# Single-buffered weight staging and output sums, a deeper product ring, and paired column-sum matmuls

A Trainium2 kernel in raw Bass, reviewed for correctness before it was run.

## The reference

~~~python
import numpy as np
import jax
import jax.numpy as jnp
def _softmax(x, axis=-1):
    return jax.nn.softmax(x, axis=axis)
def _gelu(x):
    return jax.nn.gelu(x, approximate=True)
def _silu(x):
    return jax.nn.silu(x)
def _sigmoid(x):
    return jax.nn.sigmoid(x)
def _layernorm(x, axis=-1, eps=1e-05):
    m = jnp.mean(x, axis=axis, keepdims=True)
    v = jnp.var(x, axis=axis, keepdims=True)
    return (x - m) / jnp.sqrt(v + eps)
def _scatter_add(tgt, idx, src, axis=0):
    return tgt.at[idx].add(src)
def _segment_sum(src, seg, n):
    return jax.ops.segment_sum(src, seg, n)
kernel_name = 'mk_rec_standalone_d1_rec_r8_53cfa7'
def setup_inputs(seed: int=0):
    np.random.seed(seed)
    _w = jnp.asarray
    def _rec_inputs():
        import jax
        import jax.numpy as jnp
        _rk = jax.random.key(seed)
        r_x = -0.000392918 + 0.999932 * jax.random.normal(jax.random.fold_in(_rk, 1), (2048, 32, 64), jnp.float32)
        return r_x
    r_x = _rec_inputs()
    def _L0_rec_setup():
        import jax, jax.numpy as jnp
        import numpy as np
        BATCH = 1024
        NUM_FIELDS = 32
        EMBED_DIM = 64
        NUM_IX = NUM_FIELDS * (NUM_FIELDS - 1) // 2
        key = jax.random.key(seed)
        kx, kk = jax.random.split(key)
        x = jax.random.normal(kx, (BATCH, NUM_FIELDS, EMBED_DIM), dtype=jnp.float32)
        fan = EMBED_DIM + EMBED_DIM
        limit = float(np.sqrt(6.0 / fan))
        kernel = jax.random.uniform(kk, (EMBED_DIM, NUM_IX, EMBED_DIM), dtype=jnp.float32, minval=-limit, maxval=limit)
        return {'x': x, 'kernel': kernel}
    _L0_rec_all = _L0_rec_setup()
    _L0_rec_in = {k: v for k, v in _L0_rec_all.items() if k in ('kernel',)}
    del _L0_rec_all
    return {'r_x': r_x, 'L0_rec_kernel': _L0_rec_in['kernel']}
def reference(r_x, L0_rec_kernel):
    import jax
    import jax.numpy as jnp
    def _L0_rec_ref(x, kernel):
        import jax, jax.numpy as jnp
        import numpy as np
        BATCH = 1024
        NUM_FIELDS = 32
        EMBED_DIM = 64
        NUM_IX = NUM_FIELDS * (NUM_FIELDS - 1) // 2
        num_fields = x.shape[1]
        row, col = np.triu_indices(num_fields, k=1)
        p = x[:, row]
        q = x[:, col]
        out = jnp.einsum('bni,oni,bno->bn', p, kernel, q)
        return out
    y = _L0_rec_ref(r_x, L0_rec_kernel)
    return y
_drawn_inputs = setup_inputs
def setup_inputs(seed=0):
    import zlib
    import numpy as np
    out = dict(_drawn_inputs(seed))
    spreads = {}
    factors = {}
    for name, (base, spread) in spreads.items():
        noise = np.random.default_rng([zlib.crc32(name.encode()), seed]).standard_normal(out[name].shape)
        drawn = base * np.exp(spread * noise) if base else spread * noise
        out[name] = jnp.asarray(drawn.astype(out[name].dtype))
    for name, factor in factors.items():
        out[name] = (out[name] * factor).astype(out[name].dtype)
    return out
~~~

## The kernel before

This version passed the check below.

~~~python
from contextlib import ExitStack
import concourse.bass as bass
from concourse import mybir
BATCH = 2048
FIELDS = 32
E = 64
PAIRS = FIELDS * (FIELDS - 1) // 2
NAT = 4
XT = (FIELDS - NAT) // 2
ROUNDS = XT // 2
SINGLE = XT - 1
TILES = 2 * SINGLE + 1
PLACES = SINGLE
CH = 512
CHUNKS = BATCH // CH
HB = BATCH // 2
BT = BATCH // 128
RW = NAT * E
PIECES = 4
PB = BT // PIECES
CORNER = NAT - 1
BLK = 4 * 128
KRING = 3
TBUF, PBUF = 3, 5
GROUP = SINGLE + 1
SUM_LAG = 2
ROW_LAG = 4
def steps(rows_after, tiles):
    out = []
    for t in tiles:
        out.append(("tile", t))
        out += [("row", r) for r, after in rows_after.items() if t in after]
    return out
EVEN_STEPS = steps({0: (0, 1, 3, 4), 1: (6, 7, 9, 10)}, range(0, SINGLE + 1))
ODD_STEPS = steps({2: (15, 16, 18, 19), 3: (21, 22, 23, 24)}, range(SINGLE + 1, TILES))
UNITS = []
for kind, n in EVEN_STEPS + ODD_STEPS:
    if kind == "tile":
        UNITS += [("tile", n, 0), ("tile", n, 1)]
    else:
        UNITS.append(("row", n, sum(u[:2] == ("row", n) for u in UNITS)))
NU = len(UNITS)
ROW_UNITS = [l for l, u in enumerate(UNITS) if u[0] == "row"]
CORNER_UNITS = CORNER * PIECES
T_OF = [l % TBUF for l in range(NU)]
if NU % TBUF == 1:
    T_OF[-1] = 1
P_OF = [l % PBUF for l in range(NU)]
SLOTS = [("row", 0), ("row", 0), 0, 1, 2, 3, 4, 5, ("row", 1), ("row", 1), 6, 7, 8, 9, 10, 11,
         12, SINGLE, SINGLE, 14, ("row", 2), ("row", 2), 15, 16, 17, 18, 19, 20,
         ("row", 3), ("row", 3), 21, 22, 23, 24, 25, 26]
BLOCKS = len(SLOTS) // 4
def slot_of(tile):
    return SLOTS.index(tile)
def last_unit_of_block(b):
    readers = SLOTS[4 * b:4 * b + 4]
    return max(l for l, u in enumerate(UNITS) if (u[:2] if u[0] == "row" else u[1]) in readers)
def last_unit_of_tile(tile):
    return UNITS.index(("tile", tile, 1))
def user_before(l, buffers):
    for back, units in ((0, range(l - 1, -1, -1)), (1, range(NU - 1, l, -1))):
        for m in units:
            if buffers[m] == buffers[l]:
                return back, m
def second_row(place, j):
    most = j if isinstance(j, int) else ROUNDS - 2
    return 0 if place + most < PLACES else (j + (place + 16 - PLACES)) // 16
def build(nc, x, xn, w, wc, out, out_rows):
    f32, f32r = mybir.dt.float32, mybir.dt.float32r
    ALU, ACT, AX = mybir.AluOpType, mybir.ActivationFunctionType, mybir.AxisListType
    ctx = ExitStack()
    with ctx:
        def sb(name, shape, dt=f32):
            return ctx.enter_context(nc.sbuf_tensor(name, shape, dt))
        def sem(name):
            return ctx.enter_context(nc.semaphore(name))
        xs = sb("xs", [128, XT + 2, BATCH])
        xnat = xs[:, XT:XT + 2, :].rearrange("p a b -> p (a b)").rearrange("p (t n) -> p t n", n=RW)
        stack = sb("stack", [128, 4 * BATCH], f32r)
        kraw = sb("kraw", [128, KRING, BLK])
        khi = sb("khi", [128, KRING, BLK], f32r)
        klo = sb("klo", [128, KRING, BLK], f32r)
        prod = sb("prod", [128, PBUF, HB])
        sums = sb("sums", [128, 2, CH])
        row_sums = sb("row_sums", [128, 2, BT, 2, NAT])
        ones = sb("ones", [128, 64])
        tps = ctx.enter_context(nc.psum_tensor("tps", [128, TBUF, HB], f32))
        rps = ctx.enter_context(nc.psum_tensor("rps", [128, 2, CH], f32))
        first_x = list(range(ROUNDS - 1, XT))
        corner_loaded = [sem("corner_a_half_loaded"), sem("corner_a_loaded"), sem("corner_b_loaded")]
        xnat_loaded = sem("xnat_loaded")
        x_loaded = {k: sem(f"x_loaded_{k}") for k in first_x}
        x_rest_loaded = sem("x_rest_loaded")
        kraw_loaded = [sem(f"kraw_loaded_{n}") for n in range(KRING)]
        ones_zeroed = sem("ones_zeroed")
        ones_ready = sem("ones_ready")
        khi_ready = sem("khi_ready")
        klo_ready = sem("klo_ready")
        xtmp_ready = sem("xtmp_ready")
        xhi_ready = sem("xhi_ready")
        xlo_ready = sem("xlo_ready")
        t_ready = sem("t_ready")
        prod_ready = sem("prod_ready")
        tile_summed = sem("tile_summed")
        halves_added = sem("halves_added")
        row_sums_zeroed = sem("row_sums_zeroed")
        row_reduced = sem("row_reduced")
        sums_copied = sem("sums_copied")
        sums_stored = sem("sums_stored")
        rows_stored = [sem("even_rows_stored"), sem("odd_rows_stored")]
        def units_before(i):
            return NU * i + CORNER_UNITS
        def blocks_before(i):
            return BLOCKS * i + CORNER
        def halves_before(i):
            return 8 * i + 2 * CORNER
        def pieces_before(i):
            return 4 * PIECES * i + CORNER_UNITS
        def row_of(engine, i):
            return ROUNDS - 1 - i if isinstance(i, int) else engine.snap(i * -1 + (ROUNDS - 1))
        block = ctx.enter_context(nc.Block())
        @block.sync
        def _(sp):
            def load_corner(n):
                for top in (0, E):
                    sp.dma_start(kraw[top:top + E, n, :RW], wc[n]).then_inc(kraw_loaded[n], 16)
            def load_block(i, b, first):
                n = b % KRING
                sp.wait_ge(klo_ready, blocks_before(i) + b - KRING + 1)
                for top in (0, E):
                    sp.dma_start(kraw[top:top + E, n, :], w[i, b]).then_inc(kraw_loaded[n], 16)
            def load_x(k):
                sp.dma_start(xs[:, k, :], x[k]).then_inc(x_loaded[k], 16)
            load_corner(0)
            sp.dma_start(xs[:, 0, :HB], x[XT, :, :HB]).then_inc(corner_loaded[0], 16)
            sp.dma_start(xs[:, 0, HB:], x[XT, :, HB:]).then_inc(corner_loaded[1], 16)
            load_corner(1)
            sp.dma_start(xs[0:E, 1, :], x[XT + 1, 0:E, :]).then_inc(corner_loaded[2], 16)
            load_corner(2)
            sp.dma_start(xnat, xn).then_inc(xnat_loaded, 16)
            for k in first_x[:2]:
                load_x(k)
            for b in range(BLOCKS):
                load_block(0, b, True)
                if b < KRING:
                    for k in first_x[2 + 2 * b:4 + 2 * b]:
                        load_x(k)
                elif b - KRING < ROUNDS - 1:
                    sp.wait_ge(xlo_ready, halves_before(0))
                    k = ROUNDS - 2 - (b - KRING)
                    sp.dma_start(xs[:, k, :], x[k]).then_inc(x_rest_loaded, 16)
            with sp.Fori(1, ROUNDS) as i:
                for b in range(BLOCKS):
                    load_block(i, b, False)
        @block.scalar
        def _(act):
            def split_half(k, odd, slot, h):
                src = slice(E * odd, E * odd + E)
                dst = slice(E * (1 - odd), E * (1 - odd) + E)
                at = slot * BATCH + h * HB
                source = xs[src, k, h * HB:(h + 1) * HB]
                nc.scalar.activation(stack[src, at:at + HB], source, ACT.Copy).then_inc(xtmp_ready, 1)
                nc.scalar.activation(stack[dst, at:at + HB], source, ACT.Copy).then_inc(xhi_ready, 1)
            def even_half(i, j, n, h, first):
                if h == 0:
                    if first:
                        act.wait_ge(t_ready, PIECES if n == 0 else CORNER_UNITS)
                        act.wait_ge(x_loaded[ROUNDS + i if n else j], 16)
                    else:
                        act.wait_ge(t_ready, units_before(i - 1) + last_unit_of_tile(SINGLE - 1 + n) + 1)
                split_half(ROUNDS + i if n else j, 0, n, h)
            def odd_half(i, j, n, h):
                if h == 0:
                    act.wait_ge(t_ready, units_before(i))
                split_half(ROUNDS + i if n else j, 1, 2 + n, h)
            def weights(i, b, back=0):
                n = b % KRING
                act.wait_ge(kraw_loaded[n], 32 * (KRING * i + b // KRING + 2))
                if back == "corner":
                    act.wait_ge(t_ready, (b + 1) * PIECES)
                else:
                    act.wait_ge(t_ready, units_before(i - back) + last_unit_of_block((b - KRING) % BLOCKS) + 1)
                nc.scalar.activation(khi[:, n, :], kraw[:, n, :], ACT.Copy).then_inc(khi_ready, 1)
            def store_rows(i, odd):
                act.wait_ge(row_reduced, pieces_before(i) + 2 * PIECES * (odd + 1))
                act.dma_start(out_rows[i, odd], row_sums[:, odd]).then_inc(rows_stored[odd], 16)
            def store_sums(i, odd, first):
                act.wait_ge(tile_summed, TILES * i + (TILES if odd else GROUP))
                if not first:
                    act.wait_ge(sums_stored, 16 * (2 * i + odd))
                nc.scalar.activation(sums[:, odd, :], rps[:, odd, :], ACT.Copy).then_inc(sums_copied, 1)
                act.wait_ge(sums_copied, 2 * i + odd + 1)
                act.dma_start(out[2 * i + odd], sums[:, odd, :]).then_inc(sums_stored, 16)
            def corner():
                for n in range(CORNER):
                    act.wait_ge(kraw_loaded[n], 32)
                    nc.scalar.activation(khi[:, n, :RW], kraw[:, n, :RW], ACT.Copy).then_inc(khi_ready, 1)
                    for h in range(2):
                        act.wait_ge(corner_loaded[2 if n == 2 else max(n, h)], 16)
                        split_half(n // 2, n % 2, (0, 2, 1)[n], h)
            def even_part(i, j, first):
                weights(i, 2, "corner" if first else 1)
                odd_half(i, j, 0, 0)
                if not first:
                    store_sums(i - 1, 1, False)
                    store_rows(i - 1, 1)
                weights(i, 3)
                odd_half(i, j, 0, 1)
                weights(i, 4)
                odd_half(i, j, 1, 0)
                odd_half(i, j, 1, 1)
                weights(i, 5)
            def odd_part(i, following, j, last, first=False):
                weights(i, 6)
                if not last:
                    even_half(following, j, 0, 0, False)
                store_sums(i, 0, first)
                store_rows(i, 0)
                if not last:
                    even_half(following, j, 0, 1, False)
                weights(i, 7)
                weights(i, 8)
                if not last:
                    even_half(following, j, 1, 0, False)
                    even_half(following, j, 1, 1, False)
                    weights(following, 0, 1)
                    weights(following, 1, 1)
            corner()
            for h in range(2):
                even_half(0, ROUNDS - 1, 0, h, True)
                weights(0, h, "corner")
            for h in range(2):
                even_half(0, ROUNDS - 1, 1, h, True)
            act.wait_ge(row_reduced, CORNER_UNITS)
            for odd in range(2):
                act.dma_start(out_rows[ROUNDS, odd], row_sums[:, odd]).then_inc(rows_stored[odd], 16)
            even_part(0, ROUNDS - 1, True)
            act.wait_ge(x_rest_loaded, 16 * (ROUNDS - 1))
            odd_part(0, 1, ROUNDS - 2, False, True)
            even_part(1, ROUNDS - 2, False)
            with act.Fori(2, ROUNDS) as i:
                j = row_of(act, i)
                odd_part(i - 1, i, j, False)
                even_part(i, j, False)
            odd_part(ROUNDS - 1, ROUNDS, None, True)
            store_sums(ROUNDS - 1, 1, False)
            store_rows(ROUNDS - 1, 1)
            act.wait_ge(sums_stored, 16 * 2 * ROUNDS)
            for odd in range(2):
                act.wait_ge(rows_stored[odd], 16 * (ROUNDS + 1))
        @block.gpsimd
        def _(pool):
            nc.gpsimd.memset(row_sums[:, :, :, :, :], 0.0).then_inc(row_sums_zeroed, 1)
            nc.gpsimd.memset(ones[:, :], 0.0).then_inc(ones_zeroed, 1)
            pool.wait_ge(ones_zeroed, 1)
            nc.gpsimd.memset(ones[0:E, 32:33], 1.0).then_inc(ones_ready, 1)
            nc.gpsimd.memset(ones[E:2 * E, 33:34], 1.0).then_inc(ones_ready, 1)
            pool.wait_ge(ones_ready, 2)
            pool.wait_ge(row_sums_zeroed, 1)
            def low_half(k, odd, slot, h, nth):
                src = slice(E * odd, E * odd + E)
                at = slot * BATCH + h * HB
                pool.wait_ge(xtmp_ready, nth)
                nc.gpsimd.tensor_tensor(stack[src, at:at + HB], xs[src, k, h * HB:(h + 1) * HB],
                                        stack[src, at:at + HB].bitcast(f32), ALU.subtract).then_inc(xlo_ready, 1)
            def even_half(i, j, n, h):
                low_half(ROUNDS + i if n else j, 0, n, h, halves_before(i) + 2 * n + h + 1)
            def odd_half(i, j, n, h, blocks, pieces):
                pool.wait_ge(klo_ready, blocks)
                if not (isinstance(pieces, int) and pieces == 0):
                    pool.wait_ge(halves_added, 2 * pieces)
                low_half(ROUNDS + i if n else j, 1, 2 + n, h, halves_before(i) + 4 + 2 * n + h + 1)
                pool.wait_ge(xlo_ready, halves_before(i) + 4 + 2 * n + h + 1)
            def weights(i, b, cols=BLK, nth=None):
                n = b % KRING
                pool.wait_ge(khi_ready, blocks_before(i) + b + 1 if nth is None else nth)
                nc.gpsimd.tensor_tensor(klo[:, n, :cols], kraw[:, n, :cols], khi[:, n, :cols].bitcast(f32),
                                        ALU.subtract).then_inc(klo_ready, 1)
            def piece(i, n):
                l = ROW_UNITS[n]
                v = prod[:, P_OF[l], :].rearrange("p (n o) -> p n o", o=E)
                pool.wait_ge(prod_ready, units_before(i) + l + 1)
                for m, width in enumerate((E // 2, E // 4)):
                    if m:
                        pool.wait_ge(halves_added, 2 * (4 * PIECES * i + n) + 1)
                    nc.gpsimd.tensor_tensor(v[:, :, 0:width], v[:, :, 0:width], v[:, :, width:2 * width],
                                            ALU.add).then_inc(halves_added, 1)
            def even_part(i, j):
                blocks, pieces = blocks_before(i), 4 * PIECES * i
                weights(i, 2)
                piece(i, 0)
                piece(i, 1)
                odd_half(i, j, 0, 0, blocks + 3, pieces + 2)
                piece(i, 2)
                piece(i, 3)
                weights(i, 3)
                odd_half(i, j, 0, 1, blocks + 4, pieces + 4)
                piece(i, 4)
                weights(i, 4)
                piece(i, 5)
                odd_half(i, j, 1, 0, blocks + 5, pieces + 6)
                piece(i, 6)
                piece(i, 7)
                odd_half(i, j, 1, 1, blocks + 5, pieces + 8)
                weights(i, 5)
            def odd_part(i, following, j, last):
                weights(i, 6)
                if not last:
                    even_half(following, j, 0, 0)
                piece(i, 8)
                piece(i, 9)
                if not last:
                    even_half(following, j, 0, 1)
                piece(i, 10)
                weights(i, 7)
                piece(i, 11)
                weights(i, 8)
                if not last:
                    even_half(following, j, 1, 0)
                piece(i, 12)
                piece(i, 13)
                if not last:
                    even_half(following, j, 1, 1)
                    weights(following, 0)
                piece(i, 14)
                piece(i, 15)
                if not last:
                    weights(following, 1)
            for n in range(CORNER):
                weights(0, n, RW, n + 1)
            pool.wait_ge(xlo_ready, halves_before(0))
            even_half(0, ROUNDS - 1, 0, 0)
            weights(0, 0)
            even_half(0, ROUNDS - 1, 0, 1)
            weights(0, 1)
            even_half(0, ROUNDS - 1, 1, 0)
            even_half(0, ROUNDS - 1, 1, 1)
            even_part(0, ROUNDS - 1)
            with pool.Fori(1, ROUNDS) as i:
                j = row_of(pool, i)
                odd_part(i - 1, i, j, False)
                even_part(i, j)
            odd_part(ROUNDS - 1, ROUNDS, None, True)
        @block.tensor
        def _(pe):
            def x_parts(odd, place, j, c):
                at = 2 * odd * BATCH + c * CH + second_row(place, j) * BATCH
                return stack[:, at:at + CH] if isinstance(at, int) else stack[:, bass.ds(at, CH)]
            def tile_half(j, tile, h, buf):
                if tile == SINGLE:
                    terms = [(slot_of(tile), lambda c: stack[:, 2 * BATCH + c * CH:2 * BATCH + (c + 1) * CH]),
                             (slot_of(tile) + 1, lambda c: stack[:, BATCH + c * CH:BATCH + (c + 1) * CH])]
                else:
                    odd = int(tile > SINGLE)
                    terms = [(slot_of(tile), lambda c: x_parts(odd, tile - (SINGLE + 1) * odd, j, c))]
                passes = [(part, slot, x_of) for slot, x_of in terms for part in (khi, klo)]
                for m, (part, slot, x_of) in enumerate(passes):
                    at = slot % 4 * 128
                    for c in range(2):
                        last = nc.tensor.matmul(tps[:, buf, c * CH:(c + 1) * CH],
                                                part[:, slot // 4 % KRING, at:at + 128], x_of(2 * h + c),
                                                start=m == 0, stop=m == len(passes) - 1)
                return last
            def row_piece(stack_slot, ring, piece, buf, skip=0):
                for t in range(PB):
                    first = stack_slot * BATCH + (piece * PB + t) * 128
                    for part in (khi, klo):
                        last = nc.tensor.matmul(tps[:, buf, t * RW + skip * E:(t + 1) * RW],
                                                stack[:, first:first + 128], part[:, ring, skip * E:RW],
                                                start=part is khi, stop=part is klo)
                return last
            def unit(i, j, l, first):
                kind, n, h = UNITS[l]
                back, user = user_before(l, T_OF)
                pe.wait_ge(prod_ready, units_before(i) if first and back else units_before(i - back) + user + 1)
                slot = slot_of(n) if kind == "tile" else SLOTS.index(("row", n))
                if h == 0:
                    last_slot = slot + (n == SINGLE and kind == "tile")
                    pe.wait_ge(klo_ready, blocks_before(i) + last_slot // 4 + 1)
                half = h if kind == "tile" else h * 2 // PIECES
                need = None
                if kind == "row":
                    need = n
                elif n in (0, SINGLE, SINGLE + 1):
                    need = {0: 0, SINGLE: 2, SINGLE + 1: 2}[n]
                elif (n - (SINGLE + 1) * (n > SINGLE)) + ROUNDS - 1 >= PLACES:
                    need = 1 + 2 * (n > SINGLE)
                if need is not None:
                    pe.wait_ge(xhi_ready, halves_before(i) + 2 * need + half + 1)
                    pe.wait_ge(xlo_ready, halves_before(i) + 2 * need + half + 1)
                if kind == "tile":
                    last = tile_half(j, n, h, T_OF[l])
                else:
                    last = row_piece(n, slot // 4 % KRING, h, T_OF[l])
                last.then_inc(t_ready, 1)
            def sum_tile(i, tile, first):
                odd = int(tile > SINGLE)
                place = tile - GROUP * odd
                if place == 0 and not first:
                    pe.wait_ge(sums_copied, 2 * i - 1 + odd)
                l = last_unit_of_tile(tile)
                pe.wait_ge(prod_ready, units_before(i) + l + 1)
                for c in range(CHUNKS):
                    last = nc.tensor.matmul(rps[32 * c:32 * c + 32, odd, :],
                                            ones[:, 32 - 2 * place:64 - 2 * place],
                                            prod[:, P_OF[l - 1 + c // 2], c % 2 * CH:(c % 2 + 1) * CH],
                                            start=place == 0, stop=place == GROUP - 1 - odd)
                last.then_inc(tile_summed, 1)
            def round_(i, j, first):
                for l in range(NU):
                    unit(i, j, l, first)
                    due = l - SUM_LAG
                    if due >= 0 and UNITS[due][0] == "tile" and UNITS[due][2]:
                        sum_tile(i, UNITS[due][1], first)
                    if due < 0 and not first and UNITS[due][0] == "tile" and UNITS[due][2]:
                        sum_tile(i - 1, UNITS[due][1], False)
            for n in range(CORNER_UNITS):
                row, piece = n // PIECES, n % PIECES
                if n >= TBUF:
                    pe.wait_ge(prod_ready, n - TBUF + 1)
                pe.wait_ge(klo_ready, row + 1)
                pe.wait_ge(xhi_ready, 2 * row + piece * 2 // PIECES + 1)
                pe.wait_ge(xlo_ready, 2 * row + piece * 2 // PIECES + 1)
                row_piece((0, 2, 1)[row], row, piece, n % TBUF, row + 1).then_inc(t_ready, 1)
            pe.wait_ge(ones_ready, 2)
            round_(0, ROUNDS - 1, True)
            with pe.Fori(1, ROUNDS) as i:
                j = row_of(pe, i)
                round_(i, j, False)
            sum_tile(ROUNDS - 1, TILES - 1, False)
        @block.vector
        def _(dve):
            def reduce_row(buf, half, place, piece, terms, skip=0):
                v = prod[:, buf, :].rearrange("p (t c o) -> p t c o", c=NAT, o=E)[:, :, skip:, 0:terms]
                nc.vector.tensor_reduce(row_sums[:, half, piece * PB:(piece + 1) * PB, place, skip:], v,
                                        AX.X, ALU.add).then_inc(row_reduced, 1)
            def multiply_row(piece, tbuf, pbuf, skip=0):
                def of(a):
                    return a.rearrange("p (t n) -> p t n", n=RW)[:, :, skip * E:]
                nc.vector.tensor_tensor(of(prod[:, pbuf, :]), of(tps[:, tbuf, :]),
                                        xnat[:, piece * PB:(piece + 1) * PB, skip * E:],
                                        ALU.mult).then_inc(prod_ready, 1)
            def multiply_half(i, j, tile, h, tbuf, pbuf):
                b = slice(h * HB, (h + 1) * HB)
                if tile == SINGLE:
                    for rows, k in ((slice(0, E), j), (slice(E, 2 * E), ROUNDS + i)):
                        last = nc.vector.tensor_tensor(prod[rows, pbuf, :], tps[rows, tbuf, :],
                                                       xs[rows, k, b], ALU.mult)
                else:
                    place = tile if tile < SINGLE else tile - SINGLE - 1
                    second = second_row(place, j)
                    k = j + (place + 1) if isinstance(second, int) and not second else \
                        (j * (second * -1 + 1) + (place + 1)) % (XT + 2)
                    last = nc.vector.tensor_tensor(prod[:, pbuf, :], tps[:, tbuf, :], xs[:, k, b], ALU.mult)
                last.then_inc(prod_ready, 1)
            def unit(i, j, l, first):
                kind, n, h = UNITS[l]
                back, user = user_before(l, P_OF)
                if not (first and back):
                    if UNITS[user][0] == "tile":
                        dve.wait_ge(tile_summed, TILES * (i - back) + UNITS[user][1] + 1)
                    else:
                        dve.wait_ge(row_reduced, pieces_before(i - back) + ROW_UNITS.index(user) + 1)
                dve.wait_ge(t_ready, units_before(i) + l + 1)
                if kind == "tile":
                    multiply_half(i, j, n, h, T_OF[l], P_OF[l])
                else:
                    multiply_row(h, T_OF[l], P_OF[l])
            def reduce_due(i, l):
                due = l - ROW_LAG
                if due in ROW_UNITS:
                    _, row, piece = UNITS[due]
                    n = ROW_UNITS.index(due)
                    if n in (0, 2 * PIECES):
                        dve.wait_ge(rows_stored[row // 2], 16 * (i + 1))
                    dve.wait_ge(halves_added, 2 * (4 * PIECES * i + n + 1))
                    reduce_row(P_OF[due], row // 2, row % 2, piece, E // 4)
            def round_(i, j, first):
                for l in range(NU):
                    reduce_due(i, l)
                    if first and UNITS[l][0] == "tile" and UNITS[l][2] == 0 and UNITS[l][1] + 1 < len(first_x):
                        dve.wait_ge(x_loaded[first_x[UNITS[l][1] + 1]], 16)
                    unit(i, j, l, first)
            for n in range(CORNER):
                src = slice(E * (n % 2), E * (n % 2) + E)
                for h in range(2):
                    at = (0, 2, 1)[n] * BATCH + h * HB
                    dve.wait_ge(xtmp_ready, 2 * n + h + 1)
                    nc.vector.tensor_tensor(stack[src, at:at + HB], xs[src, n // 2, h * HB:(h + 1) * HB],
                                            stack[src, at:at + HB].bitcast(f32), ALU.subtract)\
                        .then_inc(xlo_ready, 1)
            dve.wait_ge(xnat_loaded, 16)
            dve.wait_ge(row_sums_zeroed, 1)
            for n in range(CORNER_UNITS + 1):
                if n < CORNER_UNITS:
                    if n >= PBUF:
                        dve.wait_ge(row_reduced, n - PBUF + 1)
                    dve.wait_ge(t_ready, n + 1)
                    multiply_row(n % PIECES, n % TBUF, n % PBUF, n // PIECES + 1)
                if n:
                    row, piece = (n - 1) // PIECES, (n - 1) % PIECES
                    dve.wait_ge(prod_ready, n)
                    reduce_row((n - 1) % PBUF, row // 2, row % 2, piece, E, row + 1)
            dve.wait_ge(row_reduced, CORNER_UNITS)
            dve.wait_ge(x_loaded[first_x[0]], 16)
            round_(0, ROUNDS - 1, True)
            dve.wait_ge(x_rest_loaded, 16 * (ROUNDS - 1))
            with dve.Fori(1, ROUNDS) as i:
                j = row_of(dve, i)
                round_(i, j, False)
def tiles_of_round(i):
    j = ROUNDS - 1 - i
    even = [(2 * j, k) for k in range(j + 1, XT)] + [(2 * (XT - 1 - j), k) for k in range(XT - j, XT)]
    return even, [(r + 1, k) for r, k in even]
def rows_of_round(i):
    j = ROUNDS - 1 - i
    return 2 * j, 2 * (XT - 1 - j), 2 * j + 1, 2 * (XT - 1 - j) + 1
def pair_number(r, c):
    return r * FIELDS - r * (r + 1) // 2 + c - r - 1
def kernel(r_x, L0_rec_kernel):
    import numpy as np
    import concourse.bacc as bacc
    from concourse.bass_utils import run_bass_kernel_spmd
    x = np.asarray(r_x)
    wk = np.asarray(L0_rec_kernel)
    xt = np.ascontiguousarray(x.transpose(1, 2, 0)).reshape(FIELDS // 2, 2 * E, BATCH)
    xn = np.ascontiguousarray(x[:, FIELDS - NAT:].reshape(BT, 128, RW).transpose(1, 0, 2))
    by_in = wk.transpose(2, 1, 0)
    by_out = wk.transpose(0, 1, 2)
    wt = np.zeros((ROUNDS, E, 4 * BLOCKS, 2, E), wk.dtype)
    wc = np.zeros((CORNER, E, NAT, E), wk.dtype)
    order = np.zeros((2 * ROUNDS, 16, 2), np.int64) - 1
    row_order = np.zeros((ROUNDS + 1, 2, 2, NAT), np.int64) - 1
    last_fields = range(FIELDS - NAT, FIELDS)
    for i in range(ROUNDS):
        j = ROUNDS - 1 - i
        for odd, tiles in enumerate(tiles_of_round(i)):
            for s, (r, k) in enumerate(tiles):
                for m in range(2):
                    n = pair_number(r, 2 * k + m)
                    wt[i, :, slot_of(s + (SINGLE + 1) * odd), m] = by_in[:, n]
                    order[2 * i + odd, s, m] = n
        top = pair_number(2 * j, 2 * j + 1)
        low = pair_number(2 * (XT - 1 - j), 2 * (XT - 1 - j) + 1)
        wt[i, :, slot_of(SINGLE), 0] = by_out[:, top]
        wt[i, :, slot_of(SINGLE) + 1, 1] = by_in[:, low]
        order[2 * i, SINGLE] = top, low
        for row, r in enumerate(rows_of_round(i)):
            for m, c in enumerate(last_fields):
                n = pair_number(r, c)
                wt[i, :, SLOTS.index(("row", row)) + m // 2, m % 2] = by_in[:, n]
                row_order[i, row // 2, row % 2, m] = n
    for row in range(CORNER):
        for m in range(row + 1, NAT):
            n = pair_number(FIELDS - NAT + row, FIELDS - NAT + m)
            wc[row, :, m] = by_in[:, n]
            row_order[ROUNDS, row // 2, row % 2, m] = n
    wt = np.ascontiguousarray(wt.reshape(ROUNDS, E, BLOCKS, BLK).transpose(0, 2, 1, 3))
    wc = wc.reshape(CORNER, E, RW)
    f32 = mybir.dt.float32
    nc = bacc.Bacc("TRN2", target_bir_lowering=False, num_devices=1)
    arrays = {"x_t": xt, "x_nat": xn, "w_t": wt, "w_corner": wc}
    args = [nc.dram_tensor(name, a.shape, f32, kind="ExternalInput").ap() for name, a in arrays.items()]
    args += [nc.dram_tensor("sums_t", (2 * ROUNDS, 128, CH), f32, kind="ExternalOutput").ap(),
             nc.dram_tensor("row_sums_t", (ROUNDS + 1, 2, 128, BT, 2, NAT), f32, kind="ExternalOutput").ap()]
    build(nc, *args)
    got = run_bass_kernel_spmd(nc, [arrays], core_ids=[0]).results[0]
    tiles = np.asarray(got["sums_t"]).reshape(2 * ROUNDS, CHUNKS, 32, CH).transpose(1, 3, 0, 2).reshape(BATCH, -1)
    rows = np.asarray(got["row_sums_t"]).transpose(3, 2, 0, 1, 4, 5).reshape(BATCH, -1)
    result = np.empty((BATCH, PAIRS), x.dtype)
    for source, where in ((tiles, order.reshape(-1)), (rows, row_order.reshape(-1))):
        result[:, where[where >= 0]] = source[:, where >= 0]
    return result
~~~

## The change

The change spends SBUF on a deeper ring of products, seven buffers in place of five, so that VectorE can run further ahead of the column sums on TensorE. It pays for this by staging raw weights in one `kraw` block instead of a ring of three and by keeping one `sums` buffer. One `kraw_loaded` semaphore counts all loads, and each load waits until the previous block has been split into `khi` and `klo`. TensorE now issues the sums of two neighbouring tiles together, and one half of the next round's x split moves ahead of the last weight block.

~~~diff
--- before.py
+++ after.py
@@ -20,9 +20,9 @@
 PB = BT // PIECES
 CORNER = NAT - 1
 BLK = 4 * 128
 KRING = 3
-TBUF, PBUF = 3, 5
+TBUF, PBUF = 3, 7
 GROUP = SINGLE + 1
 SUM_LAG = 2
 ROW_LAG = 4
 def steps(rows_after, tiles):
@@ -76,13 +76,13 @@
             return ctx.enter_context(nc.semaphore(name))
         xs = sb("xs", [128, XT + 2, BATCH])
         xnat = xs[:, XT:XT + 2, :].rearrange("p a b -> p (a b)").rearrange("p (t n) -> p t n", n=RW)
         stack = sb("stack", [128, 4 * BATCH], f32r)
-        kraw = sb("kraw", [128, KRING, BLK])
+        kraw = sb("kraw", [128, BLK])
         khi = sb("khi", [128, KRING, BLK], f32r)
         klo = sb("klo", [128, KRING, BLK], f32r)
         prod = sb("prod", [128, PBUF, HB])
-        sums = sb("sums", [128, 2, CH])
+        sums = sb("sums", [128, CH])
         row_sums = sb("row_sums", [128, 2, BT, 2, NAT])
         ones = sb("ones", [128, 64])
         tps = ctx.enter_context(nc.psum_tensor("tps", [128, TBUF, HB], f32))
         rps = ctx.enter_context(nc.psum_tensor("rps", [128, 2, CH], f32))
@@ -90,9 +90,9 @@
         corner_loaded = [sem("corner_a_half_loaded"), sem("corner_a_loaded"), sem("corner_b_loaded")]
         xnat_loaded = sem("xnat_loaded")
         x_loaded = {k: sem(f"x_loaded_{k}") for k in first_x}
         x_rest_loaded = sem("x_rest_loaded")
-        kraw_loaded = [sem(f"kraw_loaded_{n}") for n in range(KRING)]
+        kraw_loaded = sem("kraw_loaded")
         ones_zeroed = sem("ones_zeroed")
         ones_ready = sem("ones_ready")
         khi_ready = sem("khi_ready")
         klo_ready = sem("klo_ready")
@@ -121,15 +121,16 @@
         block = ctx.enter_context(nc.Block())
         @block.sync
         def _(sp):
             def load_corner(n):
+                if n:
+                    sp.wait_ge(klo_ready, n)
                 for top in (0, E):
-                    sp.dma_start(kraw[top:top + E, n, :RW], wc[n]).then_inc(kraw_loaded[n], 16)
-            def load_block(i, b, first):
-                n = b % KRING
-                sp.wait_ge(klo_ready, blocks_before(i) + b - KRING + 1)
+                    sp.dma_start(kraw[top:top + E, :RW], wc[n]).then_inc(kraw_loaded, 16)
+            def load_block(i, b):
+                sp.wait_ge(klo_ready, blocks_before(i) + b)
                 for top in (0, E):
-                    sp.dma_start(kraw[top:top + E, n, :], w[i, b]).then_inc(kraw_loaded[n], 16)
+                    sp.dma_start(kraw[top:top + E, :], w[i, b]).then_inc(kraw_loaded, 16)
             def load_x(k):
                 sp.dma_start(xs[:, k, :], x[k]).then_inc(x_loaded[k], 16)
             load_corner(0)
             sp.dma_start(xs[:, 0, :HB], x[XT, :, :HB]).then_inc(corner_loaded[0], 16)
@@ -140,9 +141,9 @@
             sp.dma_start(xnat, xn).then_inc(xnat_loaded, 16)
             for k in first_x[:2]:
                 load_x(k)
             for b in range(BLOCKS):
-                load_block(0, b, True)
+                load_block(0, b)
                 if b < KRING:
                     for k in first_x[2 + 2 * b:4 + 2 * b]:
                         load_x(k)
                 elif b - KRING < ROUNDS - 1:
@@ -150,9 +151,9 @@
                     k = ROUNDS - 2 - (b - KRING)
                     sp.dma_start(xs[:, k, :], x[k]).then_inc(x_rest_loaded, 16)
             with sp.Fori(1, ROUNDS) as i:
                 for b in range(BLOCKS):
-                    load_block(i, b, False)
+                    load_block(i, b)
         @block.scalar
         def _(act):
             def split_half(k, odd, slot, h):
                 src = slice(E * odd, E * odd + E)
@@ -174,28 +175,28 @@
                     act.wait_ge(t_ready, units_before(i))
                 split_half(ROUNDS + i if n else j, 1, 2 + n, h)
             def weights(i, b, back=0):
                 n = b % KRING
-                act.wait_ge(kraw_loaded[n], 32 * (KRING * i + b // KRING + 2))
+                act.wait_ge(kraw_loaded, 32 * (blocks_before(i) + b + 1))
                 if back == "corner":
                     act.wait_ge(t_ready, (b + 1) * PIECES)
                 else:
                     act.wait_ge(t_ready, units_before(i - back) + last_unit_of_block((b - KRING) % BLOCKS) + 1)
-                nc.scalar.activation(khi[:, n, :], kraw[:, n, :], ACT.Copy).then_inc(khi_ready, 1)
+                nc.scalar.activation(khi[:, n, :], kraw[:, :], ACT.Copy).then_inc(khi_ready, 1)
             def store_rows(i, odd):
                 act.wait_ge(row_reduced, pieces_before(i) + 2 * PIECES * (odd + 1))
                 act.dma_start(out_rows[i, odd], row_sums[:, odd]).then_inc(rows_stored[odd], 16)
             def store_sums(i, odd, first):
                 act.wait_ge(tile_summed, TILES * i + (TILES if odd else GROUP))
-                if not first:
+                if not first or odd:
                     act.wait_ge(sums_stored, 16 * (2 * i + odd))
-                nc.scalar.activation(sums[:, odd, :], rps[:, odd, :], ACT.Copy).then_inc(sums_copied, 1)
+                nc.scalar.activation(sums[:, :], rps[:, odd, :], ACT.Copy).then_inc(sums_copied, 1)
                 act.wait_ge(sums_copied, 2 * i + odd + 1)
-                act.dma_start(out[2 * i + odd], sums[:, odd, :]).then_inc(sums_stored, 16)
+                act.dma_start(out[2 * i + odd], sums[:, :]).then_inc(sums_stored, 16)
             def corner():
                 for n in range(CORNER):
-                    act.wait_ge(kraw_loaded[n], 32)
-                    nc.scalar.activation(khi[:, n, :RW], kraw[:, n, :RW], ACT.Copy).then_inc(khi_ready, 1)
+                    act.wait_ge(kraw_loaded, 32 * (n + 1))
+                    nc.scalar.activation(khi[:, n, :RW], kraw[:, :RW], ACT.Copy).then_inc(khi_ready, 1)
                     for h in range(2):
                         act.wait_ge(corner_loaded[2 if n == 2 else max(n, h)], 16)
                         split_half(n // 2, n % 2, (0, 2, 1)[n], h)
             def even_part(i, j, first):
@@ -218,11 +219,12 @@
                 store_rows(i, 0)
                 if not last:
                     even_half(following, j, 0, 1, False)
                 weights(i, 7)
+                if not last:
+                    even_half(following, j, 1, 0, False)
                 weights(i, 8)
                 if not last:
-                    even_half(following, j, 1, 0, False)
                     even_half(following, j, 1, 1, False)
                     weights(following, 0, 1)
                     weights(following, 1, 1)
             corner()
@@ -273,9 +275,9 @@
                 pool.wait_ge(xlo_ready, halves_before(i) + 4 + 2 * n + h + 1)
             def weights(i, b, cols=BLK, nth=None):
                 n = b % KRING
                 pool.wait_ge(khi_ready, blocks_before(i) + b + 1 if nth is None else nth)
-                nc.gpsimd.tensor_tensor(klo[:, n, :cols], kraw[:, n, :cols], khi[:, n, :cols].bitcast(f32),
+                nc.gpsimd.tensor_tensor(klo[:, n, :cols], kraw[:, :cols], khi[:, n, :cols].bitcast(f32),
                                         ALU.subtract).then_inc(klo_ready, 1)
             def piece(i, n):
                 l = ROW_UNITS[n]
                 v = prod[:, P_OF[l], :].rearrange("p (n o) -> p n o", o=E)
@@ -313,11 +315,11 @@
                     even_half(following, j, 0, 1)
                 piece(i, 10)
                 weights(i, 7)
                 piece(i, 11)
+                if not last:
+                    even_half(following, j, 1, 0)
                 weights(i, 8)
-                if not last:
-                    even_half(following, j, 1, 0)
                 piece(i, 12)
                 piece(i, 13)
                 if not last:
                     even_half(following, j, 1, 1)
@@ -405,16 +407,19 @@
                                             ones[:, 32 - 2 * place:64 - 2 * place],
                                             prod[:, P_OF[l - 1 + c // 2], c % 2 * CH:(c % 2 + 1) * CH],
                                             start=place == 0, stop=place == GROUP - 1 - odd)
                 last.then_inc(tile_summed, 1)
+            def sums_due(i, l, first):
+                for tile in range(TILES):
+                    second = tile if tile == TILES - 1 else tile | 1
+                    if last_unit_of_tile(second) + SUM_LAG == l:
+                        sum_tile(i, tile, first)
             def round_(i, j, first):
                 for l in range(NU):
                     unit(i, j, l, first)
-                    due = l - SUM_LAG
-                    if due >= 0 and UNITS[due][0] == "tile" and UNITS[due][2]:
-                        sum_tile(i, UNITS[due][1], first)
-                    if due < 0 and not first and UNITS[due][0] == "tile" and UNITS[due][2]:
-                        sum_tile(i - 1, UNITS[due][1], False)
+                    if not first:
+                        sums_due(i - 1, l + NU, False)
+                    sums_due(i, l, first)
             for n in range(CORNER_UNITS):
                 row, piece = n // PIECES, n % PIECES
                 if n >= TBUF:
                     pe.wait_ge(prod_ready, n - TBUF + 1)
~~~

## The check

The check is the build for the chip, then a run in the instruction-level simulator with its race detector on. The run must end, and the outputs must be finite and agree with the reference within bounds. The ways it can end:

A. it passes
B. a data race: two accesses to the same memory (SBUF, PSUM or DRAM) that nothing orders, a PSUM bank conflict among them
C. a semaphore race: a wait that different increments can meet, or an increment or clear that is not ordered with a wait and can change what the wait sees
D. deadlock or hang: instructions wait on each other for ever, whether the build finds the cycle, the simulator stops, or the run times out
E. NaN or inf turns up in an output or on the way
F. wrong values: finite, but they differ from the reference by more than the check allows
G. a read of memory that was never written or still holds another tile's data, or an access out of bounds
H. the build refuses the kernel: no space, an operand or instruction that the hardware rules do not allow, or a check of the builder such as low-precision accumulation
I. the chip stops the program with an error

## The review, before the run

Constants: ROUNDS=7, BLOCKS=9, CORNER=3, KRING=3, NU=70, CORNER_UNITS=12.

**Space.** Per partition: `xs` 131072, `stack` 32768, `kraw` 2048, `khi` and `klo` 12288, `prod` 28672, `sums` 2048, `row_sums` 1024, `ones` 256. The total is 210176 bytes, against about 212992 usable. It fits with little to spare. PSUM still uses eight banks.

**`kraw` hazards.** The DMA writes `kraw`, ACT reads it (`khi_ready`), Pool reads it (`klo_ready`), and SP waits for `klo_ready` before the next load. The chain is complete, so there is no race. `kraw_loaded` gains 32 per block. The waits `32 * (n + 1)` and `32 * (blocks_before(i) + b + 1)` match, and no later load is in flight when they are met.

**`sums`.** `store_sums` waits `sums_stored >= 16 * (2 * i + odd)`, which covers every earlier store. One buffer is safe.

**`prod` ring.** 70 % 7 = 0, so the ring wraps cleanly. A pair's sums run after unit L+2, where L is the second tile's last unit. That unit needs the product of L-1, or of L for tiles 24 and 25. The first tile's buffer is wanted again at f+7, where f is its first unit. L-f is at most 4, so f+7 > L and no cycle forms. Tile 26 falls at step 71, which is l=1 of the next round, and the last round has its explicit `sum_tile`. The `tile_summed` order stays ascending.

**Moved `even_half(following, j, 1, 0)`.** ACT and Pool move it alike, so the `xtmp_ready` counts still agree. It waits for unit 35, which needs only blocks up to 4.

**Weight loads against the startup waits.** This is the place that deserves the least trust. `load_block` now waits `klo_ready >= blocks_before(i) + b`. The old bound was two lower, `blocks_before(i) + b - KRING + 1`. In round 0 SP interleaves the remaining x loads with the block loads: for b = 3..8, each `x_rest_loaded` DMA comes after `load_block(0, b)` in SP's program order. ACT executes `act.wait_ge(x_rest_loaded, 16 * (ROUNDS - 1))`, that is 96, before `odd_part(0, 1, ROUNDS - 2, False, True)`. All six x loads must therefore have finished before ACT runs `weights(0, 6)`.

At that wait ACT has split the three corner blocks and blocks 0..5. So `khi_ready` is 9, and `klo_ready` can reach at most 9.

- SP at b=6 needs `klo_ready >= 9`, passes, and issues the fourth x load. `x_rest_loaded` reaches 64.
- SP at b=7 needs `klo_ready >= 10`, which is block 6's low part.
- Pool's `weights(0, 6)` needs `khi_ready >= 10`, which only ACT's `weights(0, 6)` supplies.
- ACT waits for 96 and sees 64, because the loads of k=1 and k=0 sit behind SP's b=7 and b=8 waits.

This is a closed cycle: SP waits on Pool, Pool on ACT, and ACT on DMAs that SP has not issued. TensorE then stops at unit 44, which needs block 6 (`klo_ready >= 10`), and VectorE starves behind it. Nothing else increments these semaphores.

The old version met this exactly. At b=8 it needed `klo_ready >= 3 + 8 - 2 = 9`, which is the count available at ACT's wait. The ring depth was thus also what let SP get past block 8, and the x loads were not moved when it shrank.

**Steady rounds.** Outside this startup point the order of `weights` on ACT and Pool agrees. Each block's low part is reached without needing a later ACT step, so rounds 1 and up would run.

**Numerics and layout.** The hi/lo split, slots, host packing and matmul flags are unchanged. The partial corner write into `kraw[:, :RW]` is followed by full-block loads before any full read.

Chances: A 3%, B 1%, C 1%, D 92%, E 0.5%, F 0.5%, G 0.5%, H 1%, I 0.5%.

Forecast: D

## The result

The version deadlocked.

~~~text
DeadlockException: Deadlock detected!
simulate(): machine quiescent with 23 timeline(s) still parked — deadlock:
  core 0 I-102: parked on SemWait { wait: SyncWait { sync_type: semaphore, id: 117, ant_name: Some("klo_ready"), wait_mode: sem_ge_imm, wait_value: Some(10), wait_reg: None }, receive_overhead_ns: 0 }
  core 0 I-1634: parked on DeviceAcquire { device: Engine { engine: PE, component: WAIT_STAGE }, role: OTHER, parts: DeviceParts { mask: 65535, mode: 0 } }
  core 0 I-1634: parked on SemWait { wait: SyncWait { sync_type: semaphore, id: 117, ant_name: Some("klo_ready"), wait_mode: sem_ge_imm, wait_value: Some(10), wait_reg: None }, receive_overhead_ns: 29 }
  core 0 I-1635: parked on DeviceAcquire { device: Engine { engine: PE, component: WAIT_STAGE }, role: OTHER, parts: DeviceParts { mask: 65535, mode: 0 } }
  core 0 I-1636: parked on DeviceAcquire { device: Engine { engine: PE, component: WAIT_STAGE }, role: OTHER, parts: DeviceParts { mask: 65535, mode: 0 } }
  core 0 I-1637: parked on DeviceAcquire { device: Engine { engine: PE, component: WAIT_STAGE }, role: OTHER, parts: DeviceParts { mask: 65535, mode: 0 } }
  core 0 I-1639: parked on DeviceAcquire { device: Engine { engine: PE, component: WAIT_STAGE }, role: OTHER, parts: DeviceParts { mask: 65535, mode: 0 } }
  core 0 I-1640: parked on DeviceAcquire { device: Engine { engine: PE, component: WAIT_STAGE }, role: OTHER, parts: DeviceParts { mask: 65535, mode: 0 } }
  core 0 I-1641: parked on DeviceAcquire { device: Engine { engine: PE, component: WAIT_STAGE }, role: OTHER, parts: DeviceParts { mask: 65535, mode: 0 } }
  core 0 I-1642: parked on DeviceAcquire { device: Engine { engine: PE, component: WAIT_STAGE }, role: OTHER, parts: DeviceParts { mask: 65535, mode: 0 } }
  core 0 I-272: parked on SemWait { wait: SyncWait { sync_type: semaphore, id: 112, ant_name: Some("x_rest_loaded"), wait_mode: sem_ge_imm, wait_value: Some(96), wait_reg: None }, receive_overhead_ns: 4 }
  core 0 I-3251: parked on SemWait { wait: SyncWait { sync_type: semaphore, id: 124, ant_name: Some("halves_added"), wait_mode: sem_ge_imm, wait_value: Some(18), wait_reg: None }, receive_overhead_ns: 7 }
  core 0 I-3253: parked on DeviceAcquire { device: Engine { engine: DVE, component: WAIT_STAGE }, role: OTHER, parts: DeviceParts { mask: 65535, mode: 0 } }
  core 0 I-4219: parked on DeviceAcquire { device: Engine { engine: Pool, component: WAIT_STAGE }, role: OTHER, parts: DeviceParts { mask: 65535, mode: 0 } }
[cut]
~~~

## The repair

A later version passed the same check. Against the failing version:

~~~diff
--- before.py
+++ after.py
@@ -87,6 +87,7 @@
         tps = ctx.enter_context(nc.psum_tensor("tps", [128, TBUF, HB], f32))
         rps = ctx.enter_context(nc.psum_tensor("rps", [128, 2, CH], f32))
         first_x = list(range(ROUNDS - 1, XT))
+        rest_x = list(range(ROUNDS - 2, -1, -1))
         corner_loaded = [sem("corner_a_half_loaded"), sem("corner_a_loaded"), sem("corner_b_loaded")]
         xnat_loaded = sem("xnat_loaded")
         x_loaded = {k: sem(f"x_loaded_{k}") for k in first_x}
@@ -143,13 +144,13 @@
                 load_x(k)
             for b in range(BLOCKS):
                 load_block(0, b)
-                if b < KRING:
+                if b < 3:
                     for k in first_x[2 + 2 * b:4 + 2 * b]:
                         load_x(k)
-                elif b - KRING < ROUNDS - 1:
+                elif b < 6:
                     sp.wait_ge(xlo_ready, halves_before(0))
-                    k = ROUNDS - 2 - (b - KRING)
-                    sp.dma_start(xs[:, k, :], x[k]).then_inc(x_rest_loaded, 16)
+                    for k in rest_x[2 * (b - 3):2 * (b - 2)]:
+                        sp.dma_start(xs[:, k, :], x[k]).then_inc(x_rest_loaded, 16)
             with sp.Fori(1, ROUNDS) as i:
                 for b in range(BLOCKS):
                     load_block(i, b)
@@ -237,7 +238,7 @@
             for odd in range(2):
                 act.dma_start(out_rows[ROUNDS, odd], row_sums[:, odd]).then_inc(rows_stored[odd], 16)
             even_part(0, ROUNDS - 1, True)
-            act.wait_ge(x_rest_loaded, 16 * (ROUNDS - 1))
+            act.wait_ge(x_rest_loaded, 16 * len(rest_x))
             odd_part(0, 1, ROUNDS - 2, False, True)
             even_part(1, ROUNDS - 2, False)
             with act.Fori(2, ROUNDS) as i:
@@ -509,7 +510,7 @@
             dve.wait_ge(row_reduced, CORNER_UNITS)
             dve.wait_ge(x_loaded[first_x[0]], 16)
             round_(0, ROUNDS - 1, True)
-            dve.wait_ge(x_rest_loaded, 16 * (ROUNDS - 1))
+            dve.wait_ge(x_rest_loaded, 16 * len(rest_x))
             with dve.Fori(1, ROUNDS) as i:
                 j = row_of(dve, i)
                 round_(i, j, False)
~~~

## Which parts matter

Each of these was run through the same check:

- only the part of the repair at lines 90 to 90 (from `corner_loaded = [sem("corner_a_half_loaded"), sem("corner_a_loaded"), `) of the failing version: deadlocked, as before
- the repair without its part at lines 146 to 152 (from `if b < KRING:`) of the failing version: deadlocked, as before
- the repair without its part at lines 240 to 240 (from `act.wait_ge(x_rest_loaded, 16 * (ROUNDS - 1))`) of the failing version: passed the check
- the repair without its part at lines 512 to 512 (from `dve.wait_ge(x_rest_loaded, 16 * (ROUNDS - 1))`) of the failing version: passed the check

## Why

**The fault.** With a single `kraw` block, each weight load in the changed version waits for the block before it:

`sp.wait_ge(klo_ready, blocks_before(i) + b)`

In round 0 this needs `klo_ready` at 3 + b. The x loads that the next rounds need still follow `load_block(0, b)` for b = 3 to 8, one per trip, under `elif b - KRING < ROUNDS - 1:`. The fifth and sixth of them therefore sit behind the waits of b = 7 and b = 8.

**Code order, engine by engine, in round 0.**

- SP: `load_block(0, 6)` needs 9 and is followed by the fourth x load. `load_block(0, 7)` needs 10 and is followed by the fifth.
- ACT: `corner()` raises `khi_ready` to 3, and weight blocks 0 to 5 raise it to 9. Next comes `act.wait_ge(x_rest_loaded, 16 * (ROUNDS - 1))`, which is 96. Only after that does `odd_part` begin with `weights(i, 6)`.
- Pool: its `odd_part` also begins with `weights(i, 6)`, which needs `khi_ready` at 10.

SP stands at b = 7 with four x loads issued, so `x_rest_loaded` stops at 64. ACT waits for loads that SP has not issued. SP waits for Pool's low part of block 6, and Pool waits for ACT's high part of block 6.

**The message.** Only SP and TensorE wait for `klo_ready` at 10 in this round, because Pool's own waits on it ask for 6, 7 and 8. I-1634 is parked on PE, so I-102 is SP at b = 7. PE's unit 44 is the first half of tile 17, in slot 24, block 6, which needs 3 + 6 + 1 = 10.

I-272 is ACT: the other wait for 96 is VectorE's, and VectorE is still inside round 0. VectorE (I-3251) wants `halves_added` at 18, which is piece 8, unit 40, due before unit 44. In Pool's order that piece follows `weights(i, 6)`. The printed rows do not include Pool's own semaphore wait; it follows from the code.

**Why the version before ran.** Its bound was 3 + b - 2. At b = 8 that is 9, exactly what `klo_ready` can reach while ACT stands at its wait, so all six x loads could be issued.

**The repair.** The part at lines 146 to 152 removes the cycle. It issues two x loads after each of b = 3, 4 and 5. The last pair follows a wait for `klo_ready` at 8, and ACT supplies the `khi` of block 4 before its wait for 96. The order of dependence itself changes, so this is a cure. Without this part the version deadlocked as before.

Line 90 only defines `rest_x`, which the new loop uses; alone it deadlocked as before. Lines 240 and 512 rewrite 16 * 6 as `16 * len(rest_x)`, the same 96, and the check passed without either one. `if b < 3:` equals `if b < KRING:` here.

The deeper `prod` ring, the single `sums` buffer, the paired sums and the moved `even_half` stay in the passing version, so none of them needed repair. Not run: lines 90 and 146 to 152 together without both count edits, and other placements such as the last loads after b = 6, which the arithmetic would allow.

## On a chip

It would hang on a chip as well: the cycle lies in the kernel's own semaphore waits and program order, and no timing can raise `klo_ready` to 10. The Trainium skill's "Debugging Trainium Hangs" names an unsatisfiable set of semaphore waits as a cause of kernel hangs, and its DMA page says that the issuing sequencer waits before it dispatches a DMA. No run on a chip is shown.

## The review in hindsight

The forecast was right, and so was the cycle. The deciding step was counting what could exist at ACT's wait, "`khi_ready` is 9, and `klo_ready` can reach at most 9", and setting it against "SP at b=7 needs `klo_ready >= 10`". The tool printed both 10 and 96. The repair moved the two loads that the review named, k=1 and k=0, ahead of the waits of b = 7 and b = 8, and moved k=4, k=3 and k=2 earlier as well. Comparing with the old bound, 9 at b = 8, also explained why the earlier version ran.

One side remark is wrong in its second half: "TensorE then stops at unit 44 ... and VectorE starves behind it". VectorE calls `reduce_due(i, l)` before `unit(i, j, l, first)`. At l = 44 it first waits for `halves_added` at 18, for the row piece of unit 40. So it is held by Pool, and the message shows that wait. The cycle itself is unaffected.

## What to carry to other kernels

When a staging ring is made shallower, its load waits move later, and so does everything queued behind them on the same issuing engine. List the other DMAs between those loads and find who waits for each one. Then count the highest value that the semaphore the loads wait on can reach while that waiter is blocked. If a load needs more than that, issue the other DMAs ahead of it, as the passing repair did, and check that each moved DMA still follows the waits that guard its destination; the repair kept `sp.wait_ge(xlo_ready, halves_before(0))` in front of them.
